# Folding the attention key-value products of two batches into one pass, with the output-projection weights streamed from DRAM instead of kept in SBUF

A Trainium2 kernel in Tile, reviewed for correctness before it was run.

## The reference

~~~python
import numpy as np
import jax
import jax.numpy as jnp
def _softmax(x, axis=-1):
    return jax.nn.softmax(x, axis=axis)
def _gelu(x):
    return jax.nn.gelu(x, approximate=True)
def _silu(x):
    return jax.nn.silu(x)
def _sigmoid(x):
    return jax.nn.sigmoid(x)
def _layernorm(x, axis=-1, eps=1e-05):
    m = jnp.mean(x, axis=axis, keepdims=True)
    v = jnp.var(x, axis=axis, keepdims=True)
    return (x - m) / jnp.sqrt(v + eps)
def _scatter_add(tgt, idx, src, axis=0):
    return tgt.at[idx].add(src)
def _segment_sum(src, seg, n):
    return jax.ops.segment_sum(src, seg, n)
kernel_name = 'mk_seq_postln_d1_jaxref_r2_f7d420'
def setup_inputs(seed: int=0):
    np.random.seed(seed)
    _w = jnp.asarray
    def _L0_attn_setup():
        import jax, jax.numpy as jnp
        import numpy as np
        DIM = 512
        NUM_HEAD = 16
        DIM_HEAD = DIM // NUM_HEAD
        RMS_EPS = 1.1920929e-07
        EPS_LIN = 1e-06
        THETA = 10000.0
        def rmsnorm(x, g, eps=RMS_EPS):
            return x * jax.lax.rsqrt(jnp.mean(x * x, axis=-1, keepdims=True) + eps) * g
        def rope_cos_sin(seq_len, dim_head, dtype=jnp.float32):
            inv_freq = 1.0 / THETA ** (jnp.arange(0, dim_head, 2, dtype=dtype) / dim_head)
            t = jnp.arange(seq_len, dtype=dtype)
            freqs = jnp.outer(t, inv_freq)
            return (jnp.cos(freqs), jnp.sin(freqs))
        def apply_rope(t, cos, sin):
            tr = t[..., 0::2]
            ti = t[..., 1::2]
            out_r = tr * cos - ti * sin
            out_i = tr * sin + ti * cos
            return jnp.stack([out_r, out_i], axis=-1).reshape(t.shape)
        key = jax.random.key(seed)
        ks = jax.random.split(key, 5)
        B, L = (4, 2048)
        x = jax.random.normal(ks[0], (B, L, DIM), dtype=jnp.float32)
        Wqkv = jax.random.normal(ks[1], (3 * DIM, DIM), dtype=jnp.float32) * 0.02
        bqkv = jax.random.normal(ks[2], (3 * DIM,), dtype=jnp.float32) * 0.02
        gq = jnp.ones((DIM,), dtype=jnp.float32)
        gk = jnp.ones((DIM,), dtype=jnp.float32)
        Wout = jax.random.normal(ks[3], (DIM, DIM), dtype=jnp.float32) * 0.02
        bout = jax.random.normal(ks[4], (DIM,), dtype=jnp.float32) * 0.02
        gout = jnp.ones((DIM,), dtype=jnp.float32)
        return {'x': x, 'Wqkv': Wqkv, 'bqkv': bqkv, 'gq': gq, 'gk': gk, 'Wout': Wout, 'bout': bout, 'gout': gout}
    _L0_attn_in = _L0_attn_setup()
    def _L0_ffn_setup():
        import jax, jax.numpy as jnp
        import numpy as np
        DIM = 512
        def _reference_tuple_inner(x, W_r, W_k, W_v, mu_r, mu_k):
            B, T, C = x.shape
            x_prev = jnp.concatenate([jnp.zeros((B, 1, C), x.dtype), x[:, :-1, :]], axis=1)
            xr = mu_r * x + (1.0 - mu_r) * x_prev
            xk = mu_k * x + (1.0 - mu_k) * x_prev
            r = jax.nn.sigmoid(jnp.einsum('btc,dc->btd', xr, W_r))
            k = jnp.einsum('btc,dc->btd', xk, W_k)
            k_act = jnp.square(jax.nn.relu(k))
            out = r * jnp.einsum('btc,dc->btd', k_act, W_v)
            new_state = x[:, -1, :]
            return (out, new_state)
        key = jax.random.key(seed)
        ks = jax.random.split(key, 6)
        B, T, C = (8, 1024, DIM)
        x = jax.random.normal(ks[0], (B, T, C), dtype=jnp.float32)
        s = 1.0 / np.sqrt(C)
        W_r = jax.random.uniform(ks[1], (C, C), jnp.float32, -s, s)
        W_k = jax.random.uniform(ks[2], (C, C), jnp.float32, -s, s)
        W_v = jax.random.uniform(ks[3], (C, C), jnp.float32, -s, s)
        mu_r = jax.random.uniform(ks[4], (C,), jnp.float32)
        mu_k = jax.random.uniform(ks[5], (C,), jnp.float32)
        return {'x': x, 'W_r': W_r, 'W_k': W_k, 'W_v': W_v, 'mu_r': mu_r, 'mu_k': mu_k}
    _L0_ffn_in = _L0_ffn_setup()
    _d = {'L0_attn_x': _L0_attn_in['x'], 'L0_attn_Wqkv': _L0_attn_in['Wqkv'], 'L0_attn_bqkv': _L0_attn_in['bqkv'], 'L0_attn_gq': _L0_attn_in['gq'], 'L0_attn_gk': _L0_attn_in['gk'], 'L0_attn_Wout': _L0_attn_in['Wout'], 'L0_attn_bout': _L0_attn_in['bout'], 'L0_attn_gout': _L0_attn_in['gout'], 'L0_ffn_W_r': _L0_ffn_in['W_r'], 'L0_ffn_W_k': _L0_ffn_in['W_k'], 'L0_ffn_W_v': _L0_ffn_in['W_v'], 'L0_ffn_mu_r': _L0_ffn_in['mu_r'], 'L0_ffn_mu_k': _L0_ffn_in['mu_k']}
    _x0 = _d['L0_attn_x']
    _d['L0_attn_x'] = jax.random.normal(jax.random.fold_in(jax.random.key(seed), 1), (16, 1024, 512), dtype=_x0.dtype)
    del _x0
    return _d
def reference(L0_attn_x, L0_attn_Wqkv, L0_attn_bqkv, L0_attn_gq, L0_attn_gk, L0_attn_Wout, L0_attn_bout, L0_attn_gout, L0_ffn_W_r, L0_ffn_W_k, L0_ffn_W_v, L0_ffn_mu_r, L0_ffn_mu_k):
    def _L0_attn_ref(x, Wqkv, bqkv, gq, gk, Wout, bout, gout):
        import jax, jax.numpy as jnp
        import numpy as np
        DIM = 512
        NUM_HEAD = 16
        DIM_HEAD = DIM // NUM_HEAD
        RMS_EPS = 1.1920929e-07
        EPS_LIN = 1e-06
        THETA = 10000.0
        def rmsnorm(x, g, eps=RMS_EPS):
            return x * jax.lax.rsqrt(jnp.mean(x * x, axis=-1, keepdims=True) + eps) * g
        def rope_cos_sin(seq_len, dim_head, dtype=jnp.float32):
            inv_freq = 1.0 / THETA ** (jnp.arange(0, dim_head, 2, dtype=dtype) / dim_head)
            t = jnp.arange(seq_len, dtype=dtype)
            freqs = jnp.outer(t, inv_freq)
            return (jnp.cos(freqs), jnp.sin(freqs))
        def apply_rope(t, cos, sin):
            tr = t[..., 0::2]
            ti = t[..., 1::2]
            out_r = tr * cos - ti * sin
            out_i = tr * sin + ti * cos
            return jnp.stack([out_r, out_i], axis=-1).reshape(t.shape)
        B, L, D = x.shape
        qkv = x @ Wqkv.T + bqkv
        q, k, v = jnp.split(qkv, 3, axis=-1)
        q = rmsnorm(q, gq)
        k = rmsnorm(k, gk)
        split = lambda t: t.reshape(B, L, NUM_HEAD, DIM_HEAD).transpose(0, 2, 1, 3)
        q, k, v = (split(q), split(k), split(v))
        cos, sin = rope_cos_sin(L, DIM_HEAD)
        cos = cos[None, None]
        sin = sin[None, None]
        q = apply_rope(q, cos, sin)
        k = apply_rope(k, cos, sin)
        qf = jax.nn.relu(q)
        kf = jax.nn.relu(k)
        vpad = jnp.concatenate([v, jnp.ones_like(v[..., :1])], axis=-1)
        vk = jnp.einsum('bhlp,bhld->bhpd', vpad, kf)
        res = jnp.einsum('bhpd,bhld->bhlp', vk, qf)
        attn = res[..., :-1] / (res[..., -1:] + EPS_LIN)
        attn = attn.transpose(0, 2, 1, 3).reshape(B, L, D)
        out = rmsnorm(attn @ Wout.T + bout, gout)
        return out
    def _L0_ffn_ref(x, W_r, W_k, W_v, mu_r, mu_k):
        import jax, jax.numpy as jnp
        import numpy as np
        DIM = 512
        def _reference_tuple_inner(x, W_r, W_k, W_v, mu_r, mu_k):
            B, T, C = x.shape
            x_prev = jnp.concatenate([jnp.zeros((B, 1, C), x.dtype), x[:, :-1, :]], axis=1)
            xr = mu_r * x + (1.0 - mu_r) * x_prev
            xk = mu_k * x + (1.0 - mu_k) * x_prev
            r = jax.nn.sigmoid(jnp.einsum('btc,dc->btd', xr, W_r))
            k = jnp.einsum('btc,dc->btd', xk, W_k)
            k_act = jnp.square(jax.nn.relu(k))
            out = r * jnp.einsum('btc,dc->btd', k_act, W_v)
            new_state = x[:, -1, :]
            return (out, new_state)
        return _reference_tuple_inner(x, W_r, W_k, W_v, mu_r, mu_k)[0]
    x = L0_attn_x
    x = _layernorm(x + _L0_attn_ref(x, L0_attn_Wqkv, L0_attn_bqkv, L0_attn_gq, L0_attn_gk, L0_attn_Wout, L0_attn_bout, L0_attn_gout), axis=-1)
    x = _layernorm(x + _L0_ffn_ref(x, L0_ffn_W_r, L0_ffn_W_k, L0_ffn_W_v, L0_ffn_mu_r, L0_ffn_mu_k), axis=-1)
    return x
_drawn_inputs = setup_inputs
def setup_inputs(seed=0):
    import zlib
    import numpy as np
    out = dict(_drawn_inputs(seed))
    spreads = {'L0_attn_gq': (1.0, 0.6), 'L0_attn_gk': (1.0, 0.6), 'L0_attn_gout': (1.0, 0.2)}
    factors = {'L0_ffn_mu_r': 7.822}
    for name, (base, spread) in spreads.items():
        noise = np.random.default_rng([zlib.crc32(name.encode()), seed]).standard_normal(out[name].shape)
        drawn = base * np.exp(spread * noise) if base else spread * noise
        out[name] = jnp.asarray(drawn.astype(out[name].dtype))
    for name, factor in factors.items():
        out[name] = (out[name] * factor).astype(out[name].dtype)
    return out
~~~

## The kernel before

This version passed the check below.

Parts that the change does not touch are left out, as marked.

~~~python
from contextlib import ExitStack, contextmanager
import concourse.bass as bass
import concourse.tile as tile
from concourse import mybir
from concourse.masks import make_identity
from concourse._compat import with_exitstack
F32 = mybir.dt.float32
F32R = mybir.dt.float32r
BF16 = mybir.dt.bfloat16
AF = mybir.ActivationFunctionType
ALU = mybir.AluOpType
AX = mybir.AxisListType
P = 128
DIM = 512
NC_ = DIM // P
HEADS = 16
DH = 32
HH = DH // 2
NPRE = 8
NQ = 3
FIRST, STEP = 30, 8
NWARM = 8
HT = 512
NT = HT // P
RMS_EPS = 1.1920929e-07
EPS_LIN = 1e-06
LN_EPS = 1e-05
@with_exitstack
def kernel_body(
# ... lines 30 to 35 left out
    gqk: bass.AP,
    wout: bass.AP,
    bout: bass.AP,
    gout: bass.AP,
    w_r: bass.AP,
    wk: bass.AP,
    wv: bass.AP,
    mu_r: bass.AP,
    mu_k: bass.AP,
# ... lines 45 to 47 left out
):
    nc = tc.nc
    V, S, G, T = nc.vector, nc.scalar, nc.gpsimd, nc.tensor
    N = x.shape[0]
    NB = N // 8
    NH = N // NT
    const = ctx.enter_context(tc.tile_pool(name="const", bufs=1))
    dram = ctx.enter_context(tc.tile_pool(name="dram", bufs=1, space=bass.MemoryType.DRAM))
    wp = ctx.enter_context(tc.tile_pool(name="work", bufs=1))
    tp = ctx.enter_context(tc.tile_pool(name="top", bufs=1, side="right"))
    pp = ctx.enter_context(tc.tile_pool(name="psum", bufs=1, space=bass.MemoryType.PSUM))
    def f32(ap):
        return ap.bitcast(F32)
    def groups(tl):
        return tl.rearrange("p (g n) -> p g n", g=NC_)
    q_d, m_d, ks_d, w_d = {}, {}, {}, {}
    own = {}
    def ring(tag, n, outer, inner, shape, dtype, name):
        k = n % (outer + inner)
        both = wp if tag == "m" else tp
        pool, size = (both, outer) if k < outer else (own[tag], inner)
        return pool.tile(shape, dtype, tag=tag, bufs=size, name=name)
    def not_before(ins, last):
        tc.add_manual_dep(
            ins,
            last.name,
            mybir.DependencyInfo(mybir.DependencyClass.NoSync, mybir.DependencyReason.DATA),
            reason="in_order",
        )
    def last_of(engine):
        return next(i for i in reversed(nc.cur_bb.bb.instructions) if i.engine == engine)
    @contextmanager
    def in_order(engine):
# ... lines 81 to 85 left out
        for i in traced[n:]:
            if i.engine != engine:
                continue
            if last is not None:
                not_before(i, last)
            last = i
    banks = [0]
    def bank(name, k=None):
        if k is not None:
            banks[0] = k
        k = banks[0] % 8
        banks[0] += 1
        if "ps" in own and k >= 4:
            return own["ps"].tile([P, DIM], F32, tag="mm2", bufs=4, name=name)
        return pp.tile([P, DIM], F32, tag="mm", bufs=4, name=name)
    const.tile([P, 32], F32, name="fill_a")
    ident = const.tile([P, P], F32, name="ident")
    make_identity(nc, ident)
    halo = const.tile([P, NC_], F32, name="halo")
    const.tile([P, 8], F32, name="fill_b")
    rstd_all = const.tile([P, N, 2], F32, name="rstd_all")
    mhalf = const.tile([P, 2], F32, name="mhalf")
    V.memset(mhalf, -0.5)
    table = const.tile([P, 2], F32, name="table")
    b_out = tp.tile([P, DIM], F32, name="b_out")
    g_out = tp.tile([P, DIM], F32, name="g_out")
    def rsqrt(dst, src):
        G.tensor_tensor(dst, src, mhalf[:, 0 : src.shape[1]], ALU.pow)
    def junk(name):
        return tp.tile([P, DIM], BF16, tag="junk", name=f"junk{name}")
    def small(w, tag, name):
        return const.tile([P, w], F32, tag=tag, bufs=4, name=name)
    every = slice(0, DIM)
    def seeded(name, src):
        ps = bank(name)
        S.copy(ps, src)
        return ps
    def transposes(ps, blocks):
        for n, b in enumerate(blocks):
            T.matmul(
                ps[:, n * P : (n + 1) * P],
                lhsT=b,
                rhs=ident,
                is_transpose=True,
                start=(n == 0),
                stop=(n == NC_ - 1),
                skip_group_check=True,
            )
    def product(ps, pairs, rows, cols, afresh=True):
        n = len(pairs)
        for c, (a, b) in enumerate(pairs):
            for k, (u, w) in enumerate(((0, 0), (0, 1), (1, 0))):
                T.matmul(
                    ps,
                    lhsT=a[u][:, rows],
                    rhs=b[w][:, cols],
                    start=(afresh and c == 0 and k == 0),
                    stop=(c == n - 1 and k == 2),
                    skip_group_check=not afresh,
                )
    xs, qs, qT, ms, ksb = {}, {}, {}, {}, {}
    def load_m(b, c):
        n = NC_ * b + c + (2 if b > 0 else 0)
        ms[b, c] = ring("m", n, NC_, 2, [P, 2, DIM], F32R, f"mb{b}{c}")
        nc.sync.dma_start(out=f32(ms[b, c]), in_=m_d[b][:, :, c, :])
    def load_ks(b):
        ksb[b] = ring("ks", b + (b > 0), 1, 1, [P, DIM], F32, f"ksb{b}")
        nc.sync.dma_start(
            out=ksb[b], in_=ks_d[b].rearrange("g p -> (g p)").partition_broadcast(P)
        )
    def load_q(j):
        qs[j] = tp.tile([P, DIM], F32, tag="q", bufs=3, name=f"q{j}")
        nc.sync.dma_start(out=qs[j], in_=q_d[j])
    def x_tile(j):
        k = j % 11
        if k < NT:
            return tp.tile([P, DIM], F32, tag="x", bufs=NT, name=f"x{j}")
        if k < 2 * NT:
            return own["x"].tile([P, DIM], F32, tag="x", bufs=NT, name=f"x{j}")
        return tp.tile([P, DIM], F32, tag="xw", bufs=3, name=f"x{j}")
    def load_x(j, src=None, early=False):
        if early and j >= NT:
            xs[j] = tp.tile([P, DIM], F32, tag="xw", bufs=3, name=f"xw{j}")
        else:
            xs[j] = x_tile(j)
        nc.sync.dma_start(out=xs[j], in_=x[j] if src is None else src)
    def heads(tl):
        return tl.rearrange("p (h d) -> p h d", d=DH)
    def part_q(j):
        q = qs[j]
        pr = tp.tile([P, DIM], F32, tag="y", bufs=2, name=f"pr{j}")
# ... lines 177 to 186 left out
    def part_qt(j):
# ... lines 188 to 191 left out
        th = wp.tile([P, NC_, P], F32R, tag="qth", bufs=2, name=f"qth{j}")
        tl = wp.tile([P, NC_, P], F32R, tag="qtl", bufs=2, name=f"qtl{j}")
# ... lines 194 to 199 left out
    def part_m(j):
# ... lines 201 to 203 left out
        product(
# ... lines 205 to 207 left out
            every,
            afresh=False,
        )
        return ps
    def layernorm(xt, sm, name):
        for _ in layernorm_steps(xt, sm, name):
            pass
    def layernorm_steps(xt, sm, name):
        nm = small(1, "nm", f"nm{name}")
        V.tensor_scalar(nm, sm, -1.0 / DIM, None, ALU.mult)
        sq = small(1, "sq", f"sq{name}")
        S.activation(junk(name), xt, AF.Square, bias=nm, accum_out=sq)
        V.tensor_scalar(sq, sq, 1.0 / DIM, LN_EPS, ALU.mult, ALU.add)
        rs = small(1, "rs", f"rs{name}")
        rsqrt(rs, sq)
# ... lines 223 to 228 left out
    def part_y_steps(j, ps):
        y = tp.tile([P, DIM], F32, tag="y", bufs=2, name=f"y{j}")
        V.tensor_mul(y, ps, g_out)
        ss = small(1, "sq", f"yss{j}")
        S.activation(junk(f"y{j}"), ps, AF.Square, accum_out=ss)
        V.tensor_scalar(ss, ss, 1.0 / DIM, RMS_EPS, ALU.mult, ALU.add)
        rs = small(1, "rs", f"yrs{j}")
        rsqrt(rs, ss)
        yield
        sm = small(1, "sm", f"ysm{j}")
        V.scalar_tensor_tensor(xs[j], y, rs, xs[j], ALU.mult, ALU.add, accum_out=sm)
        yield
        yield from layernorm_steps(xs[j], sm, f"a{j}")
    with ExitStack() as a_ctx:
        te = a_ctx.enter_context(tc.tile_pool(name="end", bufs=1, side="right"))
        pa_ctx = a_ctx.enter_context(ExitStack())
        tx_ctx = a_ctx.enter_context(ExitStack())
        tx = tx_ctx.enter_context(tc.tile_pool(name="endkx", bufs=1, side="right"))
        tk_ctx = a_ctx.enter_context(ExitStack())
        tk = tk_ctx.enter_context(tc.tile_pool(name="endk", bufs=1, side="right"))
        i_ctx = a_ctx.enter_context(ExitStack())
        ca = i_ctx.enter_context(tc.tile_pool(name="consta", bufs=1))
        wa = i_ctx.enter_context(tc.tile_pool(name="worka", bufs=1))
        pa = pa_ctx.enter_context(tc.tile_pool(name="psuma", bufs=1, space=bass.MemoryType.PSUM))
        xts, xh, xl = {}, {}, {}
        def load_xt(i):
            xts[i] = wa.tile([P, NC_, P], F32, tag="xt", bufs=2, name=f"xt{i}")
            return nc.sync.dma_start(out=xts[i], in_=xt[i])
        def split_x(i):
            xh[i] = wa.tile([P, NC_, P], F32R, tag="xh", bufs=2, name=f"xh{i}")
            xl[i] = wa.tile([P, NC_, P], F32R, tag="xl", bufs=2, name=f"xl{i}")
            S.copy(xh[i], xts[i])
            V.tensor_sub(xl[i], xts[i], f32(xh[i]))
            xts.pop(i)
        xn, xn_in = {}, {}
        def load_xn(i):
            xn_in[i] = wa.tile([P, DIM], F32, tag="xn", bufs=1, name=f"xn{i}")
            nc.sync.dma_start(out=xn_in[i], in_=x[i])
        def split_xn(i):
            w = xn_in.pop(i)
            h = tk.tile([P, DIM], F32R, tag="xnh", bufs=2, name=f"xnh{i}")
            l = tk.tile([P, DIM], F32R, tag="xnl", bufs=2, name=f"xnl{i}")
            S.copy(h, w)
            V.tensor_sub(l, w, f32(h))
            xn[i] = h, l
        w_qk = {h: ca.tile([P, NC_, 2 * DIM], F32R, name=f"wqk_{h}") for h in "hl"}
        w_a = {h: tx.tile([P, NC_, DIM], F32R, name=f"wa_{h}") for h in "hl"}
        w_o = {h: te.tile([P, NC_, DIM], F32R, name=f"wout_{h}") for h in "hl"}
        first = {}
        def seed(i, j):
            b = b_qk[:, j * DIM : (j + 1) * DIM]
            if (i, j) in first:
                S.copy(first[i, j], b)
            else:
                first[i, j] = seeded(f"ps{'qk'[j]}{i}", b)
        def rows(tl):
            return tl.rearrange("p (h i) -> p h i", i=HH)
        def halves(tl):
            return tl.rearrange("p (h two i) -> p h two i", two=2, i=HH)
        tab, tab_d = {}, {}
        before_q2 = []
        def rope_table(i, j):
            t = i % 8
            if t not in tab_d:
                tab_d[t] = dram.tile([P, 2, 2, DIM], F32, name=f"tab_d{t}")
            for n in (1, 0):
                tb = wa.tile([P, DIM], F32, tag=f"tab{j}{n}", name=f"tab{j}{n}{i}")
                tab[i, j, n] = tb
                if i >= 8:
                    nc.sync.dma_start(out=tb, in_=tab_d[t][:, j, n, :])
                    continue
                g = g_qk[:, j * DIM : (j + 1) * DIM]
                if n == 0:
                    c = angle[0][:, t, :].unsqueeze(1).to_broadcast([P, 2 * HEADS, HH])
                    G.tensor_mul(rows(tb), rows(g), c)
                else:
                    ps = kx_bank(j + 2 * (i == 2)) if i < 3 else bank(f"ps{'qk'[j]}{i}")
                    T.matmul(ps, lhsT=cs[0:KT, t, :], rhs=gt[0:KT, j, :], start=True, stop=True)
                    S.copy(tb, ps)
                    if (i, j) == (2, 1):
                        before_q2.append(last_of(mybir.EngineType.Activation))
                    if i > 2:
                        first[i, j] = ps
                nc.sync.dma_start(out=tab_d[t][:, j, n, :], in_=tb)
        mu, omm = {}, {}
        def constants():
            nc.sync.dma_start(out=b_out, in_=bout.partition_broadcast(P))
            nc.sync.dma_start(out=g_out, in_=gout.partition_broadcast(P))
            for n, m in (("k", mu_k), ("r", mu_r)):
                mu[n] = const.tile([P, NC_], F32, name=f"mu_{n}")
                nc.sync.dma_start(out=mu[n], in_=m)
                omm[n] = const.tile([P, NC_], F32, name=f"omm_{n}")
            with nc.allow_non_contiguous_dma(reason="512 numbers"):
                nc.sync.dma_start(
                    out=bv, in_=bqkv[2 * DIM : 3 * DIM].rearrange("(g p) -> p g", p=P)
                )
        bv = te.tile([P, 64], F32, name="bv")[:, 0:NC_]
        state = {}
        ps_kx = {}
        def proj(i, j, by_part=False):
            seeds = i > 2
            ps = first.pop((i, j)) if seeds else bank(f"ps{'qk'[j]}{i}")
            cols = slice(j * DIM, (j + 1) * DIM)
            three = ((xh, "h"), (xh, "l"), (xl, "h"))
            order = [(p, c) for c in range(NC_) for p in three]
            if by_part:
                order = [(three[n], c) for n in (0, 2, 1) for c in range(NC_)]
            for n, ((a, b), c) in enumerate(order):
                T.matmul(
                    ps,
                    lhsT=a[i][:, c, :],
                    rhs=w_qk[b][:, c, cols],
                    start=(not seeds and n == 0),
                    stop=(seeds and n == 3 * NC_ - 1),
                    skip_group_check=True,
                )
            if not seeds:
                for n, r in enumerate((row_h, row_l)):
                    T.matmul(
                        ps,
                        lhsT=sel_b[:, j, :],
                        rhs=r,
                        start=False,
                        stop=(n == 1),
                        skip_group_check=True,
                    )
            return ps
        acc, ros, sums = {}, {}, {}
        def rope(i, j, ps):
            if j == 0:
                sums[i] = wa.tile([P, 2], F32, tag="ss", bufs=3, name=f"ss{i}")
            S.activation(junk(f"{i}{j}"), ps, AF.Square, accum_out=sums[i][:, j : j + 1])
            if (i, j) == (2, 0):
                not_before(last_of(mybir.EngineType.Activation), before_q2.pop())
            r = wa.tile([P, DIM], F32, tag=f"ro{j}", bufs=1 + j, name=f"ro{j}{i}")
            t2 = wa.tile([P, DIM], F32, tag="t2", name=f"t2{j}{i}")
            V.tensor_mul(t2, ps, tab.pop((i, j, 1)))
            V.tensor_mul(ps, ps, tab.pop((i, j, 0)))
            V.tensor_add(halves(r), halves(ps), halves(t2)[:, :, ::-1, :])
            if j == 0:
                q_d[i] = dram.tile([P, DIM], F32, name=f"q_d{i}")
                nc.sync.dma_start(out=q_d[i], in_=r)
                return
            ss = sums.pop(i)
            V.tensor_scalar(ss, ss, 1.0 / DIM, RMS_EPS, ALU.mult, ALU.add)
            rsqrt(rstd_all[:, i, :], ss)
            kh = tk.tile([P, DIM], F32R, tag="kh", bufs=2, name=f"kh{i}")
            kl = tk.tile([P, DIM], F32R, tag="kl", bufs=2, name=f"kl{i}")
# ... lines 377 to 381 left out
        def add_keys(i):
            b, t = divmod(i, 8)
            if t == 1:
                acc[b] = tx.tile([P, DIM], F32, tag="acc", name=f"acc{b}")
                G.tensor_add(acc[b], ros[i - 1], ros[i])
            if t > 1:
                G.tensor_add(acc[b], acc[b], ros[i])
        def add_kx(i):
            kh, kl = state.pop(i)
            h, l = xn.pop(i)
            b, t = divmod(i, 8)
            if t == 0:
                ps_kx[b] = [
                    pa.tile([P, DIM], F32, tag=f"kx{c}", bufs=1, name=f"pskx{b}{c}")
# ... lines 396 to 398 left out
            order = [(p, c) for p in three for c in range(NC_)]
            if t == 7 and i < N - 1:
                order = [(three[n], c) for c in range(NC_) for n in (0, 1, 2)]
            for (n, a, r), c in order:
                T.matmul(
                    ps_kx[b][c],
                    lhsT=a[:, c * P : (c + 1) * P],
                    rhs=r,
                    start=(t == 0 and n == 0),
                    stop=(t == 7 and n == 2),
                )
        fin, ksv = {}, {}
        def finish_a(b):
            kx = tx.tile([P, NC_, NC_, 2, P], F32R, tag="kx", name=f"kx{b}")
            for c, ps in enumerate(ps_kx.pop(b)):
                S.copy(kx[:, c, :, 0, :], groups(ps))
                V.tensor_sub(kx[:, c, :, 1, :], groups(ps), f32(kx[:, c, :, 0, :]))
            fin[b] = kx
        def split_keys(b):
            a = acc.pop(b)
            m = te.tile([P, 2, DIM], F32R, tag="m", bufs=2, name=f"ma{b}")
            S.copy(m[:, 0, :], a)
            V.tensor_sub(m[:, 1, :], a, f32(m[:, 0, :]))
            return m
        def finish_s(b, m=None):
            m = split_keys(b) if m is None else m
            ps = bank(f"psks{b}")
            for n in range(2):
                T.matmul(ps, lhsT=ones, rhs=m[:, n, :], start=(n == 0), stop=(n == 1))
            ksv[b] = tx.tile([P, DIM], F32, tag="ksv", name=f"ksv{b}")
            S.copy(ksv[b], ps)
            ks_d[b] = dram.tile([NC_, P], F32, name=f"ks_d{b}")
            nc.sync.dma_start(out=ks_d[b].rearrange("g p -> (g p)").unsqueeze(0), in_=ksv[b][0:1, :])
        def finish_b(b, places=(None, None)):
            kx, ks = fin.pop(b), ksv.pop(b)
            th = te.tile([P, NC_, P], F32R, tag="kvth", name=f"kvth{b}")
            tl = te.tile([P, NC_, P], F32R, tag="kvtl", name=f"kvtl{b}")
            for g in range(NC_):
                cols = slice(g * P, (g + 1) * P)
                if g % 2 == 0:
                    both = bank(f"pskv{b}{g}", places[g // 2])
                ps = both[:, (g % 2) * 2 * P : (g % 2 + 1) * 2 * P]
                for c in range(NC_):
                    T.matmul(
                        ps,
                        lhsT=w_a["h"][:, c, cols],
                        rhs=kx[:, c, g, :, :].rearrange("p two n -> p (two n)"),
                        start=(g % 2 == 0 and c == 0),
                        stop=False,
                        skip_group_check=True,
                    )
                    T.matmul(
                        ps[:, 0:P],
                        lhsT=w_a["l"][:, c, cols],
                        rhs=kx[:, c, g, 0, :],
                        start=False,
                        stop=(c == NC_ - 1),
                        skip_group_check=True,
                    )
                if g % 2 == 1:
                    two = slice(g - 1, g + 1)
                    kv = te.tile([P, 2, P], F32, tag="kv", bufs=1, name=f"kv{b}{g}")
                    low = both.rearrange("p (g two n) -> p g two n", g=2, two=2)
                    for n in (g - 1, g):
                        V.scalar_tensor_tensor(
                            kv[:, n % 2, :],
                            ks[:, n * P : (n + 1) * P],
                            bv[:, n : n + 1],
                            low[:, n % 2, 0, :],
                            ALU.mult,
                            ALU.add,
                        )
                    V.tensor_add(kv, kv, low[:, :, 1, :])
                    V.tensor_mul(kv, kv, mask.unsqueeze(1).to_broadcast([P, 2, P]))
                    S.copy(th[:, two, :], kv)
                    V.tensor_sub(tl[:, two, :], kv, f32(th[:, two, :]))
            fin[b] = th, tl
        def finish_c(b, g, place=None):
            th, tl = fin[b]
            if g == 0:
                m_d[b] = dram.tile([P, 2, NC_, DIM], F32, name=f"m_d{b}")
            ps = bank(f"psm{b}{g}", place)
            for n, (a, r) in enumerate(((th, "h"), (th, "l"), (tl, "h"))):
                T.matmul(ps, lhsT=a[:, g, :], rhs=w_o[r][:, g, :], start=(n == 0), stop=(n == 2))
            m = te.tile([P, 2, DIM], F32R, tag="m", bufs=2, name=f"m{b}{g}")
            S.copy(m[:, 0, :], ps)
            V.tensor_sub(m[:, 1, :], ps, f32(m[:, 0, :]))
            nc.sync.dma_start(out=m_d[b][:, :, g, :], in_=f32(m))
        late = [("a", wqkv[:, :, 2 * DIM : 3 * DIM], c) for c in range(NC_)]
        late += [("o", wout, c) for c in range(NC_)]
        for n, w in (("k", wk), ("r", w_r), ("v", wv)):
            late += [(n, w, c) for c in range(NC_)]
            w_d[n] = dram.tile([P, NC_, 2, DIM], F32, name=f"w_d{n}")
        staged = []
        def late_load(i):
            n, w, c = late.pop(0)
            st = tp.tile([P, DIM], F32, tag="xw", bufs=3, name="wstage")
            nc.sync.dma_start(out=st, in_=w[:, c, :])
            staged.append((i, n, c, st))
        def late_split():
            _, n, c, st = staged.pop(0)
            if n in "ao":
                to = {"a": w_a, "o": w_o}[n]
                h, l = (to[k][:, c, :] for k in "hl")
            else:
                m = te.tile([P, 2, DIM], F32R, tag="m", bufs=2, name=f"w{n}{c}")
                h, l = m[:, 0, :], m[:, 1, :]
            act = mybir.EngineType.Activation
            before = last_of(act)
            S.copy(h, st)
            not_before(last_of(act), before)
            V.tensor_sub(l, st, f32(h))
            if n not in "ao":
                nc.sync.dma_start(out=w_d[n][:, c, :, :], in_=f32(m))
        def kx_bank(c):
            return pa.tile([P, DIM], F32, tag=f"kx{c}", bufs=1, name=f"psb{c}")
        start_pe = a_ctx.enter_context(ExitStack())
        start_pe.enter_context(in_order(mybir.EngineType.PE))
        start_pe.enter_context(in_order(mybir.EngineType.Pool))
# ... lines 518 to 520 left out
        m0 = te.tile([P, 2, DIM], F32R, tag="m", bufs=2, name="m0")
        V.memset(f32(m0[:, 0, :]), 0.0)
        row = tp.tile([P, DIM], F32, tag="q", bufs=3, name="row")
        V.memset(row, 0.0)
        for n in range(NWARM):
            T.matmul(bank(f"pswarm{n}"), lhsT=m0[:, 0, 0:P], rhs=m0[:, 0, :], start=True, stop=True)
        S.copy(table, mhalf)
        stage = {}
        def stage_qk(j, c, dma=nc.sync):
            n = NC_ * j + c
            kind = (dict(tag="x", bufs=NT), dict(tag="xw", bufs=3), dict(tag="q", bufs=3))
            w = tp.tile([P, DIM], F32, name="wstage", **kind[(n >= NT) + (n >= NT + 3)])
            dma.dma_start(out=w, in_=wqkv[:, c, j * DIM : (j + 1) * DIM])
            stage[j, c] = w
        def split_qk(j, c):
            w = stage.pop((j, c))
            cols = slice(j * DIM, (j + 1) * DIM)
            h, l = (w_qk[k][:, c, cols] for k in "hl")
            S.copy(h, w)
            return lambda: V.tensor_sub(l, w, f32(h))
        load_xt(0)
        for c in range(NC_):
            stage_qk(0, c, (nc.sync, nc.scalar)[c % 2])
        for n, (dma, src) in enumerate(((nc.scalar, bqkv[0 : 2 * DIM]), (nc.sync, gqk))):
            dma.dma_start(
                out=row[2 * n * DH : (2 * n + 1) * DH + 1 : DH, :],
                in_=src.rearrange("(j n) -> j n", j=2),
            )
        load_xt(1)
        angle = [tp.tile([P, 8, HH], F32, tag="y", bufs=2, name=f"angle{n}") for n in range(2)]
        nc.sync.dma_start(out=angle[1], in_=sin_t)
        for c in range(NC_):
            stage_qk(1, c)
        nc.sync.dma_start(out=angle[0], in_=cos_t)
        g_qk = wp.tile([P, 2 * DIM], F32, tag="m", bufs=NC_, name="g_qk")
        nc.sync.dma_start(out=g_qk, in_=gqk.partition_broadcast(P))
        load_xn(0)
        b_qk = ca.tile([P, 2 * DIM], F32, name="b_qk")
        nc.sync.dma_start(out=b_qk, in_=bqkv[0 : 2 * DIM].partition_broadcast(P))
        sel_b = wp.tile([P, 2, 2 * P], F32R, tag="qth", bufs=2, name="sel_b")[:, :, 0:P]
        sel_g = wp.tile([P, 2, 2, P], F32R, tag="qtl", bufs=2, name="sel_g")
# ... lines 562 to 569 left out
        KT = 3 * DH
        msk = ca.tile([P, 4, HH], F32, name="msk")
        V.tensor_add(msk[:, 0, :], ident[:, 0:HH], ident[:, DH : DH + HH])
        V.tensor_add(msk[:, 0, :], msk[:, 0, :], ident[:, 2 * DH : 2 * DH + HH])
        V.tensor_scalar(msk[:, 1, :], msk[:, 0, :], -1.0, None, ALU.mult)
        mask = te.tile([P, P], BF16, name="mask")
        V.memset(mask, 0.0)
        for h in range(P // DH):
            V.memset(mask[h * DH : (h + 1) * DH, h * DH : (h + 1) * DH], 1.0)
        ones = te.tile([P, P], F32R, name="ones")
        V.memset(f32(ones), 1.0)
        cs6 = wp.tile([P, 8, P], F32, tag="m", bufs=NC_, name="cs6")[:, :, 0:KT]
# ... lines 582 to 589 left out
        row_h = wp.tile([P, DIM], F32R, tag="qth", bufs=2, name="row_h")
        row_l = wp.tile([P, DIM], F32R, tag="qtl", bufs=2, name="row_l")
        S.copy(row_h, row)
        V.tensor_sub(row_l, row, f32(row_h))
        ahead = {(0, 0): proj(0, 0, by_part=True)}
        split_x(1)
        lows = [split_qk(1, c) for c in range(2)]
        gt = wp.tile([P, 2, DIM], F32R, tag="m", bufs=NC_, name="gt")
        for j in range(2):
            ps = kx_bank(j)
            for n, r in enumerate((row_h, row_l)):
                T.matmul(ps, lhsT=sel_g[:, j, n, :], rhs=r, start=(n == 0), stop=(n == 1))
            V.tensor_mul(
                halves(gt[:, j, :]),
                halves(ps),
                msk[:, 0:2, :].unsqueeze(1).to_broadcast([P, HEADS, 2, HH]),
            )
        for low in lows:
            low()
        cs = wp.tile([P, 8, P], F32R, tag="m", bufs=NC_, name="cs")
        for n in range(2):
            ps = kx_bank(2 + n)
            part = slice(NC_ * n, NC_ * (n + 1))
            for t in range(NC_):
                T.matmul(
                    ps[0:KT, t * P : (t + 1) * P],
                    lhsT=cs6[:, NC_ * n + t, :],
                    rhs=ident,
                    is_transpose=True,
                    start=(t == 0),
                    stop=(t == NC_ - 1),
                    skip_group_check=True,
                )
            S.copy(cs[0:KT, part, :], groups(ps)[0:KT])
            low = slice(2 * DH, KT)
            V.tensor_sub(cs[low, part, :], groups(ps)[low], f32(cs[low, part, :]))
        lows = [split_qk(1, c) for c in (2, 3)]
# ... lines 627 to 633 left out
        def early(i):
            load = load_xt(i + 2)
            rope(i, 0, ahead.pop((i, 0)))
            rope_table(i + 1, 0)
            if i > 1:
# ... lines 639 to 649 left out
            add_keys(i)
            late_step(i, load)
        def late_step(i, load):
            if staged and staged[0][0] <= i - 2:
                late_split()
            if i == 7:
                with tc.issue_after(load.ins):
                    constants()
            if i == 12:
                for n in "kr":
                    V.tensor_scalar(omm[n], mu[n], -1.0, 1.0, ALU.mult, ALU.add)
            if late and (3 <= i < 11 or i % 8 in (7, 0, 1) and not 23 <= i <= 26 and i > 14):
                with tc.issue_after(load.ins):
                    late_load(i)
        loads_m = {23 + c: (0, c) for c in range(NC_)}
        loads_m.update({n: (1, c) for c, n in enumerate((95, 96, 97, 103))})
        def slot(i):
            last = i == N - 1
            if i + 2 < N:
                load = load_xt(i + 2)
            b, t = divmod(i - 2, 8)
            if b >= 0 and t == 7:
                finish_a(b)
            qk = [ahead.pop((i, j)) if (i, j) in ahead else proj(i, j) for j in range(2)]
            if not last:
                split_x(i + 1)
            split_xn(i)
            if not last:
                load_xn(i + 1)
            if b >= 0 and t == 7:
                finish_s(b)
            if i - 3 >= 0 and (i - 3) % 8 == 7:
                finish_b((i - 3) // 8)
            if i - 11 >= 0 and (i - 11) % 8 < NC_:
                finish_c((i - 11) // 8, (i - 11) % 8)
            add_kx(i - 1)
            for j in range(2):
                rope(i, j, qk[j])
            add_keys(i)
            if not last:
                for j in range(2):
                    rope_table(i + 1, j)
                for j in range(2):
                    seed(i + 1, j)
            if i + 2 < N:
                late_step(i, load)
            j, late_by = divmod(i - FIRST, STEP)
            if i in loads_m:
                with tc.issue_after(load.ins):
                    load_m(*loads_m[i])
            if j + 1 in (0, NPRE) and late_by == STEP - 1:
                with tc.issue_after(load.ins):
                    load_ks((j + 1) // 8)
            if 0 <= j < NPRE + NQ:
                b = j // 8
                if late_by == 0:
                    with tc.issue_after(load.ins):
                        load_q(j)
                        load_x(j, early=j < NPRE)
# ... lines 709 to 712 left out
                if late_by == 2 and j < NPRE:
                    part_s(j)
                    part_y(j, part_m(j))
                    if j >= NT:
                        x1_d[j] = dram.tile([P, DIM], F32, name=f"x1_d{j}")
                        nc.sync.dma_start(out=x1_d[j], in_=xs.pop(j))
        x1_d = {}
        tp.tile([P, 56], F32, name="fill_top")
        for i in range(8):
            early(i)
        start_pe.close()
        for i in range(8, N - 1):
            slot(i)
        end = ctx.enter_context(ExitStack())
# ... lines 727 to 729 left out
        cb = ctx.enter_context(tc.tile_pool(name="constb", reuse_waits="tile", bufs=1))
        wm = ctx.enter_context(tc.tile_pool(name="workm", reuse_waits="tile", bufs=1))
        w_f = {}
        def load_w(n, pool):
            if n not in w_f:
                w_f[n] = pool.tile([P, NC_, 2, DIM], F32R, name=f"w_{n}")
            for c in range(NC_):
                nc.sync.dma_start(out=f32(w_f[n][:, c, :, :]), in_=w_d[n][:, c, :, :])
        mix, turned = {}, {}
        def turn(s, c, k=None):
            ps = bank(f"pst{s}{c}", k)
            transposes(ps, [xs[NT * s + t][:, c * P : (c + 1) * P] for t in range(NT)])
            turned[s, c] = ps
        mixed = {}
        def mix_a(s, c, n):
            ps = turned[s, c]
            m = wm.tile([P, HT], F32, tag="mix", bufs=3, name=f"mix{n}{s}{c}")
            mixed[s, n, c] = m
            S.activation(m, ps, AF.Copy, scale=mu[n][:, c : c + 1])
            V.scalar_tensor_tensor(
                m[:, 1:HT], ps[:, 0 : HT - 1], omm[n][:, c : c + 1], m[:, 1:HT], ALU.mult, ALU.add
            )
            if s % 2 == 1:
                V.scalar_tensor_tensor(
                    m[:, 0:1], halo[:, c : c + 1], omm[n][:, c : c + 1], m[:, 0:1], ALU.mult, ALU.add
                )
        def mix_b(s, c, n):
            ps = turned[s, c]
            m = mixed.pop((s, n, c))
            bufs = 5 if n == "k" else 6
            mh = wm.tile([P, HT], F32R, tag=f"m{n}h", bufs=bufs, name=f"m{n}h{s}{c}")
            ml = wm.tile([P, HT], F32R, tag=f"m{n}l", bufs=bufs, name=f"m{n}l{s}{c}")
            S.copy(mh, m)
            by_v = c == 3 if s == 0 and n == "k" else n == "r" and s > 1
            (V if by_v else G).tensor_sub(ml, m, f32(mh))
            mix[s, n, c] = mh, ml
            if n == "r" and s % 2 == 0:
                V.tensor_copy(halo[:, c : c + 1], ps[:, HT - 1 : HT])
        def mix_t(s, c, n):
            mix_a(s, c, n)
# ... lines 770 to 775 left out
        def w_pair(n, c):
            return w_f[n][:, c, 0, :], w_f[n][:, c, 1, :]
        def product_k(s, o, k=None):
            ps = bank(f"psk{s}{o}", k)
            product(
                ps,
                [(w_pair("k", c), mix[s, "k", c]) for c in range(NC_)],
                slice(o * P, (o + 1) * P),
                every,
            )
            return ps
        def part_fk(s, o, k=None, ps=None):
            if ps is None:
                ps = product_k(s, o, k)
            r = wb.tile([P, HT], F32, tag="r", bufs=2, name=f"r{s}{o}")
            S.activation(r, ps, AF.Relu)
            kh = wb.tile([P, HT], F32R, tag="kah", bufs=5, name=f"kah{s}{o}")
            kl = wb.tile([P, HT], F32R, tag="kal", bufs=5, name=f"kal{s}{o}")
# ... lines 794 to 817 left out
        own["ps"] = ctx.enter_context(
            tc.tile_pool(name="psumb", reuse_waits="tile", bufs=1, space=bass.MemoryType.PSUM)
# ... lines 820 to 833 left out
        wb = ctx.enter_context(tc.tile_pool(name="workb", reuse_waits="tile", bufs=1))
# ... lines 835 to 850 left out
    wc = ctx.enter_context(tc.tile_pool(name="workc", reuse_waits="tile", bufs=1, side="right"))
    own["x"] = own["m"] = wc
    w_f["v"] = wc.tile([P, NC_, 2, DIM], F32R, name="w_v")
# ... lines 854 to 856 left out
    def part_fr(s, t):
# ... lines 858 to 864 left out
        gate[s, t] = wb.tile([P, DIM], F32, tag="gate", bufs=4, name=f"gate{s}{t}")
# ... lines 866 to 936 left out
):
# ... lines 938 to 972 left out
    for name, a in given.items():
        a = np.ascontiguousarray(a)
        arrays[f"in_{name}_dram"] = a
        args.append(
            nc.dram_tensor(
# ... lines 978 to 980 left out
    args.append(
        nc.dram_tensor("out_0_dram", given["x"].shape, F32, kind="ExternalOutput").ap()
# ... lines 983 to 988 left out
~~~

## The change

The first 14 batches are handled as 7 pairs. The raw key-times-x sums of two batches are kept in one F32 tile, split into high and low parts one column group at a time, and multiplied by `w_a` in matmuls up to 512 wide that serve both batches at once. The key-sum row goes through a shared DRAM tile and comes back broadcast to all partitions. To make room for the staging tile, the split `wout` weights go to DRAM and return one group at a time through a two-slot ring; the last two batches keep the unpaired path and get all four groups back, two in the ring and two in the staging slot.

~~~diff
--- before.py
+++ after.py
@@ -18,8 +18,9 @@
 HH = DH // 2
 NPRE = 8
 NQ = 3
 FIRST, STEP = 30, 8
+PAIRS = 7
 NWARM = 8
 HT = 512
 NT = HT // P
 RMS_EPS = 1.1920929e-07
@@ -97,13 +98,11 @@
         banks[0] += 1
         if "ps" in own and k >= 4:
             return own["ps"].tile([P, DIM], F32, tag="mm2", bufs=4, name=name)
         return pp.tile([P, DIM], F32, tag="mm", bufs=4, name=name)
-    const.tile([P, 32], F32, name="fill_a")
+    halo = const.tile([P, NC_], F32, name="halo")
     ident = const.tile([P, P], F32, name="ident")
     make_identity(nc, ident)
-    halo = const.tile([P, NC_], F32, name="halo")
-    const.tile([P, 8], F32, name="fill_b")
     rstd_all = const.tile([P, N, 2], F32, name="rstd_all")
     mhalf = const.tile([P, 2], F32, name="mhalf")
     V.memset(mhalf, -0.5)
     table = const.tile([P, 2], F32, name="table")
@@ -272,9 +271,8 @@
             V.tensor_sub(l, w, f32(h))
             xn[i] = h, l
         w_qk = {h: ca.tile([P, NC_, 2 * DIM], F32R, name=f"wqk_{h}") for h in "hl"}
         w_a = {h: tx.tile([P, NC_, DIM], F32R, name=f"wa_{h}") for h in "hl"}
-        w_o = {h: te.tile([P, NC_, DIM], F32R, name=f"wout_{h}") for h in "hl"}
         first = {}
         def seed(i, j):
             b = b_qk[:, j * DIM : (j + 1) * DIM]
             if (i, j) in first:
@@ -321,9 +319,9 @@
             with nc.allow_non_contiguous_dma(reason="512 numbers"):
                 nc.sync.dma_start(
                     out=bv, in_=bqkv[2 * DIM : 3 * DIM].rearrange("(g p) -> p g", p=P)
                 )
-        bv = te.tile([P, 64], F32, name="bv")[:, 0:NC_]
+        bv = te.tile([P, NC_], F32, name="bv")
         state = {}
         ps_kx = {}
         def proj(i, j, by_part=False):
             seeds = i > 2
@@ -406,17 +404,26 @@
                     rhs=r,
                     start=(t == 0 and n == 0),
                     stop=(t == 7 and n == 2),
                 )
-        fin, ksv = {}, {}
+        fin, ksv, kxf, w_o, staged_kx = {}, {}, {}, {}, {}
+        def paired(b):
+            return b < 2 * PAIRS
         def finish_a(b):
+            if paired(b):
+                p, s = divmod(b, 2)
+                if s == 0:
+                    kxf[p] = tx.tile([P, 2, NC_, DIM], F32, tag="kx", name=f"kxf{p}")
+                for c, ps in enumerate(ps_kx.pop(b)):
+                    S.copy(kxf[p][:, s, c, :], ps)
+                return
             kx = tx.tile([P, NC_, NC_, 2, P], F32R, tag="kx", name=f"kx{b}")
             for c, ps in enumerate(ps_kx.pop(b)):
                 S.copy(kx[:, c, :, 0, :], groups(ps))
                 V.tensor_sub(kx[:, c, :, 1, :], groups(ps), f32(kx[:, c, :, 0, :]))
             fin[b] = kx
         def split_keys(b):
-            a = acc.pop(b)
+            a = acc[b]
             m = te.tile([P, 2, DIM], F32R, tag="m", bufs=2, name=f"ma{b}")
             S.copy(m[:, 0, :], a)
             V.tensor_sub(m[:, 1, :], a, f32(m[:, 0, :]))
             return m
@@ -424,16 +431,89 @@
             m = split_keys(b) if m is None else m
             ps = bank(f"psks{b}")
             for n in range(2):
                 T.matmul(ps, lhsT=ones, rhs=m[:, n, :], start=(n == 0), stop=(n == 1))
-            ksv[b] = tx.tile([P, DIM], F32, tag="ksv", name=f"ksv{b}")
-            S.copy(ksv[b], ps)
-            ks_d[b] = dram.tile([NC_, P], F32, name=f"ks_d{b}")
-            nc.sync.dma_start(out=ks_d[b].rearrange("g p -> (g p)").unsqueeze(0), in_=ksv[b][0:1, :])
+            if paired(b):
+                row = acc.pop(b)[0:1, :]
+                S.copy(row, ps[0:1, :])
+            else:
+                ksv[b] = tx.tile([P, DIM], F32, tag="ksv", name=f"ksv{b}")
+                S.copy(ksv[b], ps)
+                row = ksv[b][0:1, :]
+            p, s = divmod(b, 2)
+            if s == 0:
+                ks_p[p] = dram.tile([2, NC_, P], F32, name=f"ks_d{p}")
+            ks_d[b] = ks_p[p][s]
+            nc.sync.dma_start(out=ks_d[b].rearrange("g p -> (g p)").unsqueeze(0), in_=row)
+        ks_p = {}
+        def load_ksv(p, half):
+            ksv[p, half] = tx.tile([P, 2, 2 * P], F32, tag="ksv", name=f"ksv{p}{half}")
+            cols = slice(half * 2 * P, (half + 1) * 2 * P)
+            nc.sync.dma_start(
+                out=ksv[p, half],
+                in_=ks_p[p].rearrange("s g n -> s (g n)")[:, cols].partition_broadcast(P),
+            )
+        def load_wo(g):
+            w_o[g] = te.tile([P, 2, DIM], F32R, tag="wo", bufs=2, name=f"wo{g}")
+            nc.sync.dma_start(out=f32(w_o[g]), in_=w_d["o"][:, g, :, :])
+        def load_wo_last(g):
+            if g == 2:
+                both = te.tile([P, 2, 2, DIM], F32R, tag="stage", name="wo_last")
+                w_o[2], w_o[3] = both[:, 0], both[:, 1]
+            nc.sync.dma_start(out=f32(w_o[g]), in_=w_d["o"][:, g, :, :])
+        def split_kx(p, g):
+            st = te.tile([P, NC_, 2, 2, P], F32R, tag="stage", name=f"kx{p}{g}")
+            for s in range(2):
+                a = kxf[p][:, s, :, g * P : (g + 1) * P]
+                S.copy(st[:, :, s, 0, :], a)
+                V.tensor_sub(st[:, :, s, 1, :], a, f32(st[:, :, s, 0, :]))
+            staged_kx[p] = st
+        def parts(b, n):
+            th, tl = (
+                te.tile([P, 2, P], F32R, tag=f"kv{k}", bufs=2, name=f"kv{k}{b}{n}")
+                for k in ("th", "tl")
+            )
+            return th, tl
+        def finish_pair(p, g):
+            st = staged_kx.pop(p)
+            cols = slice(g * P, (g + 1) * P)
+            ps = bank(f"pskv{p}{g}")
+            four = ps.rearrange("p (s two n) -> p s two n", s=2, two=2)
+            for c in range(NC_):
+                T.matmul(
+                    ps,
+                    lhsT=w_a["h"][:, c, cols],
+                    rhs=st[:, c].rearrange("p s two n -> p (s two n)"),
+                    start=(c == 0),
+                    stop=False,
+                    skip_group_check=True,
+                )
+                T.matmul(
+                    four[:, :, 0, :],
+                    lhsT=w_a["l"][:, c, cols],
+                    rhs=st[:, c, :, 0, :],
+                    start=False,
+                    stop=(c == NC_ - 1),
+                    skip_group_check=True,
+                )
+            kv = te.tile([P, 2, P], F32, tag="kv", bufs=1, name=f"kv{p}{g}")
+            V.scalar_tensor_tensor(
+                kv,
+                ksv[p, g // 2][:, :, g % 2 * P : (g % 2 + 1) * P],
+                bv[:, g : g + 1],
+                four[:, :, 0, :],
+                ALU.mult,
+                ALU.add,
+            )
+            V.tensor_add(kv, kv, four[:, :, 1, :])
+            V.tensor_mul(kv, kv, mask.unsqueeze(1).to_broadcast([P, 2, P]))
+            th, tl = parts(p, g)
+            S.copy(th, kv)
+            V.tensor_sub(tl, kv, f32(th))
+            for s in range(2):
+                fin[2 * p + s, g] = th[:, s, :], tl[:, s, :]
         def finish_b(b, places=(None, None)):
             kx, ks = fin.pop(b), ksv.pop(b)
-            th = te.tile([P, NC_, P], F32R, tag="kvth", name=f"kvth{b}")
-            tl = te.tile([P, NC_, P], F32R, tag="kvtl", name=f"kvtl{b}")
             for g in range(NC_):
                 cols = slice(g * P, (g + 1) * P)
                 if g % 2 == 0:
                     both = bank(f"pskv{b}{g}", places[g // 2])
@@ -455,9 +535,8 @@
                         stop=(c == NC_ - 1),
                         skip_group_check=True,
                     )
                 if g % 2 == 1:
-                    two = slice(g - 1, g + 1)
                     kv = te.tile([P, 2, P], F32, tag="kv", bufs=1, name=f"kv{b}{g}")
                     low = both.rearrange("p (g two n) -> p g two n", g=2, two=2)
                     for n in (g - 1, g):
                         V.scalar_tensor_tensor(
@@ -469,25 +548,26 @@
                             ALU.add,
                         )
                     V.tensor_add(kv, kv, low[:, :, 1, :])
                     V.tensor_mul(kv, kv, mask.unsqueeze(1).to_broadcast([P, 2, P]))
-                    S.copy(th[:, two, :], kv)
-                    V.tensor_sub(tl[:, two, :], kv, f32(th[:, two, :]))
-            fin[b] = th, tl
+                    th, tl = parts(b, g)
+                    S.copy(th, kv)
+                    V.tensor_sub(tl, kv, f32(th))
+                    for n in (g - 1, g):
+                        fin[b, n] = th[:, n % 2, :], tl[:, n % 2, :]
         def finish_c(b, g, place=None):
-            th, tl = fin[b]
+            th, tl = fin.pop((b, g))
             if g == 0:
                 m_d[b] = dram.tile([P, 2, NC_, DIM], F32, name=f"m_d{b}")
             ps = bank(f"psm{b}{g}", place)
-            for n, (a, r) in enumerate(((th, "h"), (th, "l"), (tl, "h"))):
-                T.matmul(ps, lhsT=a[:, g, :], rhs=w_o[r][:, g, :], start=(n == 0), stop=(n == 2))
+            for n, (a, r) in enumerate(((th, 0), (th, 1), (tl, 0))):
+                T.matmul(ps, lhsT=a, rhs=w_o[g][:, r, :], start=(n == 0), stop=(n == 2))
             m = te.tile([P, 2, DIM], F32R, tag="m", bufs=2, name=f"m{b}{g}")
             S.copy(m[:, 0, :], ps)
             V.tensor_sub(m[:, 1, :], ps, f32(m[:, 0, :]))
             nc.sync.dma_start(out=m_d[b][:, :, g, :], in_=f32(m))
         late = [("a", wqkv[:, :, 2 * DIM : 3 * DIM], c) for c in range(NC_)]
-        late += [("o", wout, c) for c in range(NC_)]
-        for n, w in (("k", wk), ("r", w_r), ("v", wv)):
+        for n, w in (("o", wout), ("k", wk), ("r", w_r), ("v", wv)):
             late += [(n, w, c) for c in range(NC_)]
             w_d[n] = dram.tile([P, NC_, 2, DIM], F32, name=f"w_d{n}")
         staged = []
         def late_load(i):
@@ -496,20 +576,19 @@
             nc.sync.dma_start(out=st, in_=w[:, c, :])
             staged.append((i, n, c, st))
         def late_split():
             _, n, c, st = staged.pop(0)
-            if n in "ao":
-                to = {"a": w_a, "o": w_o}[n]
-                h, l = (to[k][:, c, :] for k in "hl")
+            if n == "a":
+                h, l = (w_a[k][:, c, :] for k in "hl")
             else:
                 m = te.tile([P, 2, DIM], F32R, tag="m", bufs=2, name=f"w{n}{c}")
                 h, l = m[:, 0, :], m[:, 1, :]
             act = mybir.EngineType.Activation
             before = last_of(act)
             S.copy(h, st)
             not_before(last_of(act), before)
             V.tensor_sub(l, st, f32(h))
-            if n not in "ao":
+            if n != "a":
                 nc.sync.dma_start(out=w_d[n][:, c, :, :], in_=f32(m))
         def kx_bank(c):
             return pa.tile([P, DIM], F32, tag=f"kx{c}", bufs=1, name=f"psb{c}")
         start_pe = a_ctx.enter_context(ExitStack())
@@ -657,12 +736,12 @@
                     constants()
             if i == 12:
                 for n in "kr":
                     V.tensor_scalar(omm[n], mu[n], -1.0, 1.0, ALU.mult, ALU.add)
-            if late and (3 <= i < 11 or i % 8 in (7, 0, 1) and not 23 <= i <= 26 and i > 14):
+            if late and (3 <= i < 11 or i % 16 > 10 and not 27 <= i < 32):
                 with tc.issue_after(load.ins):
                     late_load(i)
-        loads_m = {23 + c: (0, c) for c in range(NC_)}
+        loads_m = {28 + c: (0, c) for c in range(NC_)}
         loads_m.update({n: (1, c) for c, n in enumerate((95, 96, 97, 103))})
         def slot(i):
             last = i == N - 1
             if i + 2 < N:
@@ -677,12 +756,19 @@
             if not last:
                 load_xn(i + 1)
             if b >= 0 and t == 7:
                 finish_s(b)
-            if i - 3 >= 0 and (i - 3) % 8 == 7:
-                finish_b((i - 3) // 8)
-            if i - 11 >= 0 and (i - 11) % 8 < NC_:
-                finish_c((i - 11) // 8, (i - 11) % 8)
+            p, u = divmod(i - 18, 16)
+            if 0 <= p < PAIRS and u in (0, 2, 4, 6):
+                split_kx(p, u // 2)
+            if 0 <= p < PAIRS and u in (1, 3, 5, 7):
+                finish_pair(p, u // 2)
+            if 0 <= p < PAIRS and 2 <= u < 10:
+                finish_c(2 * p + u % 2, u // 2 - 1)
+            if i == 8 * 2 * PAIRS + 10:
+                finish_b(2 * PAIRS)
+            if 0 <= i - 8 * 2 * PAIRS - 11 < NC_:
+                finish_c(2 * PAIRS, i - 8 * 2 * PAIRS - 11)
             add_kx(i - 1)
             for j in range(2):
                 rope(i, j, qk[j])
             add_keys(i)
@@ -692,8 +778,18 @@
                 for j in range(2):
                     seed(i + 1, j)
             if i + 2 < N:
                 late_step(i, load)
+            if 0 <= p < PAIRS and u in (0, 1, 3, 4, 5, 7):
+                with tc.issue_after(load.ins):
+                    if u % 4 == 0:
+                        load_ksv(p, u // 4)
+                    else:
+                        load_wo(u // 2)
+            u = i - 8 * 2 * PAIRS - 9
+            if 0 <= u < NC_:
+                with tc.issue_after(load.ins):
+                    (load_wo, load_wo_last)[u % 2]((0, 2, 1, 3)[u])
             j, late_by = divmod(i - FIRST, STEP)
             if i in loads_m:
                 with tc.issue_after(load.ins):
                     load_m(*loads_m[i])
@@ -716,9 +812,8 @@
                     if j >= NT:
                         x1_d[j] = dram.tile([P, DIM], F32, name=f"x1_d{j}")
                         nc.sync.dma_start(out=x1_d[j], in_=xs.pop(j))
         x1_d = {}
-        tp.tile([P, 56], F32, name="fill_top")
         for i in range(8):
             early(i)
         start_pe.close()
         for i in range(8, N - 1):
~~~

## The check

The check is the build for the chip, then a run in the instruction-level simulator with its race detector on. The run must end, and the outputs must be finite and agree with the reference within bounds. The ways it can end:

A. it passes
B. a data race: two accesses to the same memory (SBUF, PSUM or DRAM) that nothing orders, a PSUM bank conflict among them
C. a semaphore race: a wait that different increments can meet, or an increment or clear that is not ordered with a wait and can change what the wait sees
D. deadlock or hang: instructions wait on each other for ever, whether the build finds the cycle, the simulator stops, or the run times out
E. NaN or inf turns up in an output or on the way
F. wrong values: finite, but they differ from the reference by more than the check allows
G. a read of memory that was never written or still holds another tile's data, or an access out of bounds
H. the build refuses the kernel: no space, an operand or instruction that the hardware rules do not allow, or a check of the builder such as low-precision accumulation
I. the chip stops the program with an error

## The review, before the run

There are 128 tiles of 128 rows, 16 batches of 8, and `PAIRS = 7`. Pair p occupies slots 18+16p onward, and batches 14 and 15 are unpaired.

**`kx` (one slot).** `kxf[p]` is filled in slots 16p+9 and 16p+17 and last read by `split_kx(p, 3)` in slot 16p+24. The next fill is in 16p+25, and batch 14 writes in 121 after a last read in 120. Safe.

**`stage` (one slot).** It is split at u = 0, 2, 4, 6 and consumed by `finish_pair` at u = 1, 3, 5, 7. `wo_last` first writes it in slot 122, after `finish_pair(6, 3)` in 121. The handover is safe.

**`ksv` (one slot).** The half loads at u = 0 and 4 precede their readers. In slot 121 `finish_s(14)` writes `ksv[14]` before the code reaches `finish_pair(6, 3)`, which still reads `ksv[6, 1]`. That copy must wait for the later read. The read needs `stage`, `w_a`, the `kv` slot and one more `mm` bank. Live banks are q121, k121, psks and pskv, four of four, so there is no cycle.

**`kvth`/`kvtl` (two slots).** `parts(14, 3)` in slot 122 waits for `finish_c(13, 3)` in 123. That matmul does not depend on `parts(14, 3)`, and the pskv bank is released without it. No cycle.

**`acc`.** The key-sum row overwrites `acc[b][0:1]` after both readers in `split_keys`. The next `acc` tile waits for the outgoing DMA. Safe.

**Late loads.** Slots 3–10, 11–15, 43–47 and 59–60 give 8+5+5+2 = 20, matching the 20 entries. `w_d["o"]` is split by slot 12 and first read in 19.

**`m_d[0]`.** It is complete in slot 26; `load_m` now starts at 28 and `part_m(0)` runs in 32. Safe.

**Space.** `w_o` gave up 16 KiB; `wo` (2 × 4 KiB) and `stage` (8 KiB) take the same. `kvth` and `kvtl` keep their totals, and the fills and `bv` shrink. It should fit.

**Shapes and numerics.** `four[:, :, 0, :]` is [P, 2, 128] against `st[:, c, :, 0, :]`. The start matmul covers the whole bank, and the three product terms are unchanged.

**`w_o`, the least trustworthy place.** In the steady state, groups load at the end of u = 1, 3, 5, 7 and are used at u = 2–3, 4–5, 6–7, 8–9. Two slots suffice. The tail overlaps the last pair, though:

- Slot 121 (u = 7): `load_wo(3)` binds `w_o[3]` to the ring tile, then `load_wo(0)` runs.
- Slot 122 (u = 8): `finish_c(12, 3)` uses that ring tile correctly. At the end of the slot, `load_wo_last(2)` executes `w_o[2], w_o[3] = both[:, 0], both[:, 1]`. Only half 0 gets a DMA.
- Slot 123: divmod(105, 16) = (6, 9), so `finish_c(2 * p + u % 2, u // 2 - 1)` is `finish_c(13, 3)`. It reads `w_o[3]`, which is now `both[:, 1]`.
- Slot 124: `load_wo_last(3)` first writes `both[:, 1]`.

Batch 13's last group therefore multiplies by a half tile that nothing has written. Tile's tracking cannot help: no earlier write of those bytes exists, so there is no read-after-write edge, and the slot-124 DMA is merely ordered behind the read. The correctly loaded `wo3` is left without its second reader.

The bytes held the second half of `kx63`, so they still belong to an earlier tile and the simulator refuses the read. A data race is unlikely, because the previous tile's writes were already ordered before PE by `finish_pair(6, 3)`. If the read were let through, batch 13 would get wrong values. Nothing in the visible code rebinds `w_o[3]` between slots 122 and 123.

Chances: A 2, B 3, C 1, D 4, E 5, F 6, G 73, H 5, I 1.

Forecast: G

## The result

The version read memory that it had not written, or went out of bounds.

~~~text
RuntimeError: Attempt to read data for sbuf tensor wo_last_12867 (id: 2828) accessed memory that's potentially conflicting with
  - kx63_12523 (line 464, id: 2758)
~~~

## The repair

A later version passed the same check. Against the failing version:

~~~diff
--- before.py
+++ after.py
@@ -451,20 +451,20 @@
             nc.sync.dma_start(
                 out=ksv[p, half],
                 in_=ks_p[p].rearrange("s g n -> s (g n)")[:, cols].partition_broadcast(P),
             )
         def load_wo(g):
             w_o[g] = te.tile([P, 2, DIM], F32R, tag="wo", bufs=2, name=f"wo{g}")
             nc.sync.dma_start(out=f32(w_o[g]), in_=w_d["o"][:, g, :, :])
         def load_wo_last(g):
             if g == 2:
-                both = te.tile([P, 2, 2, DIM], F32R, tag="stage", name="wo_last")
-                w_o[2], w_o[3] = both[:, 0], both[:, 1]
+                w_o["last"] = te.tile([P, 2, 2, DIM], F32R, tag="stage", name="wo_last")
+            w_o[g] = w_o["last"][:, g - 2]
             nc.sync.dma_start(out=f32(w_o[g]), in_=w_d["o"][:, g, :, :])
         def split_kx(p, g):
             st = te.tile([P, NC_, 2, 2, P], F32R, tag="stage", name=f"kx{p}{g}")
             for s in range(2):
                 a = kxf[p][:, s, :, g * P : (g + 1) * P]
                 S.copy(st[:, :, s, 0, :], a)
                 V.tensor_sub(st[:, :, s, 1, :], a, f32(st[:, :, s, 0, :]))
             staged_kx[p] = st
         def parts(b, n):
~~~

## Why

The fault is the early rebinding in `load_wo_last`: at `g == 2` it executes `w_o[2], w_o[3] = both[:, 0], both[:, 1]`. The same call then issues only the DMA for `w_o[2]`. From that moment the name `w_o[3]` means a half tile that nothing has written.

The slots can be counted. With `PAIRS = 7`, the last pair is `p = 6`, and `divmod(i - 18, 16)` puts `u` at slot 114 + u. The tail index is `u = i - 8 * 2 * PAIRS - 9`, which is `i - 121`.

1. Slot 120: `split_kx(6, 3)` fills the single `stage` slot with the tile named `kx63`.
2. Slot 121: `finish_pair(6, 3)` reads that tile. At the end of the slot `load_wo(3)` binds `w_o[3]` to a loaded tile of the `wo` ring, and the tail calls `load_wo(0)`.
3. Slot 122: `finish_c(12, 3)` uses the ring tile. At the end of the slot `load_wo_last(2)` takes the `stage` slot, loads half 0, and points `w_o[3]` at half 1.
4. Slot 123: `finish_c(2 * p + u % 2, u // 2 - 1)` with `u = 9` is `finish_c(13, 3)`. Its `rhs=w_o[g][:, r, :]` reads half 1.
5. Slot 124: `load_wo_last(3)` would have loaded half 1.

Both tiles are 8 KiB per partition. Half 1 of `wo_last` covers bytes 4096 to 8191, where `kx63` held its groups c = 2 and 3. The simulator therefore reports a read of `wo_last_12867` that is "potentially conflicting with" `kx63_12523`. Line 464, counted from the first line of the repair's hunk, is the `st = te.tile(...)` line in `split_kx`.

The message does not name the reading instruction. The code leaves one candidate in the printed parts: the other reads of `wo_last` by `finish_c(14, 2)` and `finish_c(14, 3)` come in slots 125 and 126, after both loads.

Tile's dependency tracking could not mend this. The read comes before the slot-124 DMA in code order, so that DMA must follow the read, not the reverse.

The repair keeps the tile under `w_o["last"]` and binds with `w_o[g] = w_o["last"][:, g - 2]`, one group per call. `w_o[3]` now stays on the ring tile until the end of slot 124, so `finish_c(13, 3)` multiplies by the weights that `load_wo(3)` loaded.

The ring allows it. The next `wo` tile after `wo0` is `wo1`, loaded at the end of slot 123, after `finish_c(13, 3)` in code. Rebinding `w_o[2]` in slot 122 was always harmless, because `finish_c(13, 2)` is in slot 121.

This is a cure, not a silencing: the operand changes from unwritten bytes to the intended weights, and the repaired version passes. The `te.tile` call is the same allocation, held in `w_o["last"]` instead of `both`, and the two DMA lines are unchanged. No part of the pairing, the `ksv` path or the slot sizes was touched, and all of these pass as written.

The size of the numerical error, had the read been allowed, is not settled (not run).

## On a chip

By the code, yes: `finish_c(13, 3)` depends on `finish_pair(6, 3)`, so its read would come after `kx63` was complete, and the later DMA must wait for the read, so the matmul would use stale split key-times-x sums in place of the weights. Batch 13 would get finite wrong values with no error raised. No chip run is shown.

## The review in hindsight

The review named the fault and the letter. The step that decided it was following the name `w_o[3]` through the slots where the last pair overlaps the tail. It computed divmod(105, 16) = (6, 9), read off `finish_c(13, 3)` in slot 123, and set it between the rebinding at the end of slot 122 and the load in slot 124.

It also predicted the old tile in the message: "The bytes held the second half of `kx63`, so they still belong to an earlier tile and the simulator refuses the read." Checking `w_o` separately from its storage is what made this possible. The `stage` slot itself is handed over in the right order, as the review said, and the fault lies only in which tile the dictionary entry names.

The doubts it closed, over `ksv`, `kvth`/`kvtl`, space and late loads, agree with the repaired version passing with those parts unchanged.

## What to carry to other kernels

When a dictionary of tiles is rebound ahead of its data, list every reader between the rebinding and the load, in code order. Do this above all where a steady loop overlaps a special tail: compute both index formulas for the same trip and see which tile each name means. Binding a name in the same call that issues its load keeps the old tile in use until the replacement's load is issued; if a new tile of the ring is written before the old tile's last reader in code order, check too that this reader does not depend, directly or not, on that write. Dependency tracking cannot supply a write that comes later in code than the read.
